# Narrower, more numerous PE warm-up matmuls, and a later place for the squared-norm row among the next batch's Gram matmuls

A Trainium2 kernel in raw Bass, reviewed for correctness before it was run.

## The reference

~~~python
import numpy as np
import jax
import jax.numpy as jnp
def _softmax(x, axis=-1):
    return jax.nn.softmax(x, axis=axis)
def _gelu(x):
    return jax.nn.gelu(x, approximate=True)
def _silu(x):
    return jax.nn.silu(x)
def _sigmoid(x):
    return jax.nn.sigmoid(x)
def _layernorm(x, axis=-1, eps=1e-05):
    m = jnp.mean(x, axis=axis, keepdims=True)
    v = jnp.var(x, axis=axis, keepdims=True)
    return (x - m) / jnp.sqrt(v + eps)
def _scatter_add(tgt, idx, src, axis=0):
    return tgt.at[idx].add(src)
def _segment_sum(src, seg, n):
    return jax.ops.segment_sum(src, seg, n)
kernel_name = 'mk_xattn_seq_d2_seqx_r8_6285d1'
def setup_inputs(seed: int=0):
    np.random.seed(seed)
    _w = jnp.asarray
    def _rec_inputs():
        import jax
        import jax.numpy as jnp
        _rk = jax.random.key(seed)
        x = 0.0002279 + 0.9999 * jax.random.normal(jax.random.fold_in(_rk, 1), (4, 256, 512), jnp.float32)
        _lenS = 256 - jax.random.randint(jax.random.fold_in(_rk, 7), (4,), 0, max(1, 256 // 4) + 1, jnp.int32)
        _lenS2 = 1601 - jax.random.randint(jax.random.fold_in(_rk, 8), (4,), 0, max(1, 1601 // 4) + 1, jnp.int32)
        _ctx_4096P = jax.random.normal(jax.random.fold_in(_rk, 11), (4, 16, 512), jnp.float32)
        _ctx_4096c = jax.random.dirichlet(jax.random.fold_in(_rk, 511), 0.3 * jnp.ones((16,), jnp.float32), (4, 1601))
        _ctx_4096t = jnp.einsum('bsk,bkd->bsd', _ctx_4096c, _ctx_4096P)
        _ctx_4096t = _ctx_4096t * jax.lax.rsqrt(jnp.mean(jnp.square(_ctx_4096t)) + 1e-12) * 0.953939
        ctx_4096 = -0.000702761 + 1.00443 * (_ctx_4096t + 0.3 * jax.random.normal(jax.random.fold_in(_rk, 611), (4, 1601, 512), jnp.float32))
        fside_BxSxS_0 = -0.000132966 + 0.0502041 * jax.random.normal(jax.random.fold_in(_rk, 12), (4, 256, 256), jnp.float32)
        return (x, ctx_4096, fside_BxSxS_0)
    x, ctx_4096, fside_BxSxS_0 = _rec_inputs()
    def _L0_xattn_setup():
        import jax, jax.numpy as jnp
        import numpy as np
        K = 8
        NUM_BLOCKS = 4
        SLOPE = 0.01
        def _lrelu(x):
            return jnp.where(x >= 0, x, SLOPE * x)
        def _knn_indices(xyz, k):
            sq = jnp.sum(xyz * xyz, axis=1)
            d2 = sq[:, :, None] + sq[:, None, :] - 2.0 * jnp.einsum('bdn,bdm->bnm', xyz, xyz)
            _, idx = jax.lax.top_k(-d2, k)
            return idx
        def _group_point(p, idx_t):
            return jnp.take_along_axis(p[:, :, None, :], idx_t, axis=3)
        key = jax.random.key(seed)
        k1, k2, k3, k4 = jax.random.split(key, 4)
        b, n, d = (4, 512, 64)
        xyz = jax.random.normal(k1, (b, 3, n), dtype=jnp.float32)
        points = jax.random.normal(k2, (b, d, n), dtype=jnp.float32)
        w_center = jax.random.normal(k3, (NUM_BLOCKS, d, d), dtype=jnp.float32) * 0.05
        w_neighbor = jax.random.normal(k4, (NUM_BLOCKS, d, d), dtype=jnp.float32) * 0.05
        return {'xyz': xyz, 'points': points, 'w_center': w_center, 'w_neighbor': w_neighbor}
    _L0_xattn_all = _L0_xattn_setup()
    _L0_xattn_in = {k: v for k, v in _L0_xattn_all.items() if k in ()}
    del _L0_xattn_all
    def _L1_xattn_setup():
        import jax, jax.numpy as jnp
        import numpy as np
        K = 8
        NUM_BLOCKS = 4
        SLOPE = 0.01
        def _lrelu(x):
            return jnp.where(x >= 0, x, SLOPE * x)
        def _knn_indices(xyz, k):
            sq = jnp.sum(xyz * xyz, axis=1)
            d2 = sq[:, :, None] + sq[:, None, :] - 2.0 * jnp.einsum('bdn,bdm->bnm', xyz, xyz)
            _, idx = jax.lax.top_k(-d2, k)
            return idx
        def _group_point(p, idx_t):
            return jnp.take_along_axis(p[:, :, None, :], idx_t, axis=3)
        key = jax.random.key(seed)
        k1, k2, k3, k4 = jax.random.split(key, 4)
        b, n, d = (4, 512, 64)
        xyz = jax.random.normal(k1, (b, 3, n), dtype=jnp.float32)
        points = jax.random.normal(k2, (b, d, n), dtype=jnp.float32)
        w_center = jax.random.normal(k3, (NUM_BLOCKS, d, d), dtype=jnp.float32) * 0.05
        w_neighbor = jax.random.normal(k4, (NUM_BLOCKS, d, d), dtype=jnp.float32) * 0.05
        return {'xyz': xyz, 'points': points, 'w_center': w_center, 'w_neighbor': w_neighbor}
    _L1_xattn_all = _L1_xattn_setup()
    _L1_xattn_in = {k: v for k, v in _L1_xattn_all.items() if k in ()}
    del _L1_xattn_all
    return {'x': x, 'ctx_4096': ctx_4096, 'fside_BxSxS_0': fside_BxSxS_0}
def reference(x, ctx_4096, fside_BxSxS_0):
    import jax
    import jax.numpy as jnp
    def _L0_xattn_ref(xyz, points, w_center, w_neighbor):
        import jax, jax.numpy as jnp
        import numpy as np
        K = 8
        NUM_BLOCKS = 4
        SLOPE = 0.01
        def _lrelu(x):
            return jnp.where(x >= 0, x, SLOPE * x)
        def _knn_indices(xyz, k):
            sq = jnp.sum(xyz * xyz, axis=1)
            d2 = sq[:, :, None] + sq[:, None, :] - 2.0 * jnp.einsum('bdn,bdm->bnm', xyz, xyz)
            _, idx = jax.lax.top_k(-d2, k)
            return idx
        def _group_point(p, idx_t):
            return jnp.take_along_axis(p[:, :, None, :], idx_t, axis=3)
        idx = _knn_indices(xyz, K)
        idx_t = jnp.transpose(idx, (0, 2, 1))[:, None, :, :]
        for i in range(NUM_BLOCKS):
            shortcut = points
            p = _lrelu(points)
            g = _group_point(p, idx_t)
            c = jnp.einsum('oi,bin->bon', w_center[i], p)
            gn = jnp.einsum('oi,bikn->bokn', w_neighbor[i], g)
            points = (c + gn.sum(axis=2)) / (K + 1.0) + shortcut
        return points
    def _L1_xattn_ref(xyz, points, w_center, w_neighbor):
        import jax, jax.numpy as jnp
        import numpy as np
        K = 8
        NUM_BLOCKS = 4
        SLOPE = 0.01
        def _lrelu(x):
            return jnp.where(x >= 0, x, SLOPE * x)
        def _knn_indices(xyz, k):
            sq = jnp.sum(xyz * xyz, axis=1)
            d2 = sq[:, :, None] + sq[:, None, :] - 2.0 * jnp.einsum('bdn,bdm->bnm', xyz, xyz)
            _, idx = jax.lax.top_k(-d2, k)
            return idx
        def _group_point(p, idx_t):
            return jnp.take_along_axis(p[:, :, None, :], idx_t, axis=3)
        idx = _knn_indices(xyz, K)
        idx_t = jnp.transpose(idx, (0, 2, 1))[:, None, :, :]
        for i in range(NUM_BLOCKS):
            shortcut = points
            p = _lrelu(points)
            g = _group_point(p, idx_t)
            c = jnp.einsum('oi,bin->bon', w_center[i], p)
            gn = jnp.einsum('oi,bikn->bokn', w_neighbor[i], g)
            points = (c + gn.sum(axis=2)) / (K + 1.0) + shortcut
        return points
    x = _L0_xattn_ref(ctx_4096, x, fside_BxSxS_0, fside_BxSxS_0)
    x = _L1_xattn_ref(ctx_4096, x, fside_BxSxS_0, fside_BxSxS_0)
    return x
_drawn_inputs = setup_inputs
def setup_inputs(seed=0):
    import zlib
    import numpy as np
    out = dict(_drawn_inputs(seed))
    spreads = {}
    factors = {}
    for name, (base, spread) in spreads.items():
        noise = np.random.default_rng([zlib.crc32(name.encode()), seed]).standard_normal(out[name].shape)
        drawn = base * np.exp(spread * noise) if base else spread * noise
        out[name] = jnp.asarray(drawn.astype(out[name].dtype))
    for name, factor in factors.items():
        out[name] = (out[name] * factor).astype(out[name].dtype)
    return out
~~~

## The kernel before

This version passed the check below.

~~~python
import concourse.bass as bass
from concourse import mybir
from contextlib import ExitStack
def knn_blocks_kernel(nc: bass.Bass, x: bass.AP, ctx_4096: bass.AP, fside: bass.AP, out: bass.AP):
    fp32 = mybir.dt.float32
    fp32r = mybir.dt.float32r
    bf16 = mybir.dt.bfloat16
    ALU = mybir.AluOpType
    ACT = mybir.ActivationFunctionType
    P = 128
    B, C, N = x.shape
    POINT_DIM = ctx_4096.shape[1]
    BLOCKS = fside.shape[0]
    LAYERS = 2 * BLOCKS
    K = 8
    SLOPE = 0.01
    CH = C // P
    NB = N // P
    KT = POINT_DIM // P
    HALF = P // 2
    LAST = KT * P + HALF
    WARM_UP = 7
    TAKEN = -3.4028234663852886e38
    CHUNKS = [range(0, 4), range(4, 8), range(8, KT)]
    LOADS = [(0, 1, 0), (1, 1, 0), (2, 2, 0), (4, 4, 1), (8, 4, 2)]
    assert KT == 12 and LAST == POINT_DIM - 1 and NB == 4 and CH == 2 and K == 8
    es = ExitStack()
    with es:
        def sb(name, shape, dt):
            return es.enter_context(nc.sbuf_tensor(name, shape, dt))
        def sem(name):
            return es.enter_context(nc.semaphore(name))
        points = sb("points", [P, KT, N], fp32)
        rest = sb("rest", [P, N], fp32)
        hi_lo = sb("hi_lo", [P, N], fp32r)
        lo_hi = sb("lo_hi", [P, N], fp32r)
        last_row = sb("last_row", [P, B, N], fp32)
        last_col = sb("last_col", [P, B, NB], fp32)
        gram = sb("gram", [P, NB, N], fp32)
        dist = sb("dist", [P, NB, N], fp32)
        half_diag = sb("half_diag", [P, N], fp32)
        diag_hi = sb("diag_hi", [P, N], fp32r)
        diag_lo = sb("diag_lo", [P, N], fp32r)
        half_sq = sb("half_sq", [P, NB], fp32)
        top8 = sb("top8", [P, NB, K], fp32)
        marked = sb("marked", [P, NB, N], fp32)
        nbr = sb("nbr", [P, NB, N], bf16)
        adj = sb("adj", [P, B, NB, N], fp32r)
        ident = sb("ident", [P, P], fp32)
        ident_b = sb("ident_b", [P, P], bf16)
        ones = sb("ones", [P, P], fp32r)
        warm = sb("warm", [P, N], bf16)
        eye_wide = sb("eye_wide", [P, 2 * N - P], fp32)
        w_raw = sb("w_raw", [P, BLOCKS, CH, C], fp32)
        w_t = sb("w_t", [P, BLOCKS, CH, C], fp32)
        state = sb("state", [P, B, CH, N], fp32)
        relu = sb("relu", [P, B, CH, N], fp32)
        y_hi = sb("y_hi", [P, 2, NB, C], fp32r)
        y_lo = sb("y_lo", [P, 2, NB, C], fp32r)
        bank = [es.enter_context(nc.psum_tensor(f"bank{i}", [P, N], fp32)) for i in range(8)]
        SQ_BANK, LOW_BANKS, TR_BANKS = 4, (5, 4), (4, 5)
        Y_BANKS = ((0, 1), (2, 3))
        OUT_BANKS = ((6, 7), (4, 5))
        FIRST_OUT_BANKS = ((6, 7), (6, 7))
        points_in = [sem(f"points_in_{n}") for n in range(len(LOADS))]
        rest_in = sem("rest_in")
        last_in = sem("last_in")
        w_in = sem("w_in")
        x_in = [sem(f"x_in_{b}") for b in range(B)]
        stored = sem("stored")
        eye_zeroed = sem("eye_zeroed")
        consts_ready = sem("consts_ready")
        warm_ready = sem("warm_ready")
        last_col_ready = sem("last_col_ready")
        rest_hi_ready = sem("rest_hi_ready")
        rest_ready = sem("rest_ready")
        w_turned = sem("w_turned")
        w_ready = sem("w_ready")
        chunk_used = sem("chunk_used")
        gram_done = sem("gram_done")
        gram_ready = sem("gram_ready")
        diag_ready = sem("diag_ready")
        diag_hi_ready = sem("diag_hi_ready")
        diag_split = sem("diag_split")
        sq_row_ready = sem("sq_row_ready")
        dist_ready = sem("dist_ready")
        low_turned = sem("low_turned")
        low_copied = sem("low_copied")
        marked_ready = sem("marked_ready")
        nbr_ready = sem("nbr_ready")
        nbr_turned = sem("nbr_turned")
        adj_ready = sem("adj_ready")
        relu_ready = sem("relu_ready")
        y_done = sem("y_done")
        y_hi_ready = sem("y_hi_ready")
        y_lo_ready = sem("y_lo_ready")
        out_done = sem("out_done")
        state_ready = sem("state_ready")
        block = es.enter_context(nc.Block())
        @block.sync
        def _(sp):
            def load_points(b, n):
                first, tiles, _ = LOADS[n]
                src = ctx_4096[b, 0:KT * P, :].rearrange("(p t) c -> p t c", t=KT)
                sp.dma_start(points[:, first:first + tiles, :], src[:, first:first + tiles, :])\
                  .then_inc(points_in[n], 16)
            def load_rest(b):
                for half in range(2):
                    sp.dma_start(rest[half * HALF:(half + 1) * HALF, :], ctx_4096[b, KT * P:LAST, :])\
                      .then_inc(rest_in, 16)
            for n in range(len(LOADS)):
                load_points(0, n)
            load_rest(0)
            sp.dma_start(w_raw[:, :, :, :], fside.rearrange("l (h p) i -> p l h i", p=P)).then_inc(w_in, 16)
            sp.dma_start(last_row[:, :, :], ctx_4096[:, LAST, :].partition_broadcast(P)).then_inc(last_in, 16)
            for b in range(B):
                sp.dma_start(state[:, b, :, :], x[b, :, :].rearrange("(h p) n -> p h n", p=P)).then_inc(x_in[b], 16)
            with sp.Fori(1, B) as b:
                for n, (_, _, chunk) in enumerate(LOADS):
                    if chunk < 2:
                        sp.wait_ge(chunk_used, b * 2 - 1 + chunk)
                    else:
                        sp.wait_ge(gram_done, b * NB)
                    load_points(b, n)
                load_rest(b)
            for b in range(B):
                for h in range(CH):
                    sp.wait_ge(state_ready, 2 * (B * (LAYERS - 1) + b) + h + 1)
                    sp.dma_start(out[b, h * P:(h + 1) * P, :], state[:, b, h, :]).then_inc(stored, 16)
            sp.wait_ge(stored, 16 * B * CH)
        @block.gpsimd
        def _(pool):
            pool.memset(ones[:, :].bitcast(fp32), 1.0).then_inc(consts_ready, 1)
            pool.memset(ident[:, :], 0.0).then_inc(eye_zeroed, 1)
            pool.memset(ident_b[:, :], 0.0).then_inc(eye_zeroed, 1)
            pool.memset(eye_wide[:, :], 0.0).then_inc(eye_zeroed, 1)
            pool.wait_ge(eye_zeroed, 3)
            for tile in (ident[:, :], ident_b[:, :], eye_wide[:, N - P:N]):
                pool.affine_select(out=tile, in_=tile, compare_op=ALU.not_equal, fill=1.0, base=0,
                                   pattern=[[-1, P]], channel_multiplier=1).then_inc(consts_ready, 1)
        @block.tensor
        def _(pe):
            def gram_rows(b, chunk, i, first_batch=False):
                for t in CHUNKS[chunk]:
                    if i == 0:
                        for n, (first, _, _) in enumerate(LOADS):
                            if first == t:
                                pe.wait_ge(points_in[n], 16 * (b + 1))
                    if t == 0 and not first_batch:
                        pe.wait_ge(gram_ready, b * NB - NB + i + 1)
                    mm = nc.tensor.matmul(bank[i][:, 0:N - i * P], points[:, t, i * P:(i + 1) * P],
                                          points[:, t, i * P:N], start=(t == 0), stop=False)
                if chunk == 2:
                    if i == 0:
                        pe.wait_ge(rest_ready, 2 * (b + 1))
                    for moving in (hi_lo, lo_hi):
                        mm = nc.tensor.matmul(bank[i][:, 0:N - i * P], hi_lo[:, i * P:(i + 1) * P],
                                              moving[:, i * P:N], start=False, stop=(moving is lo_hi))
                    mm.then_inc(gram_done, 1)
                elif i == NB - 1:
                    mm.then_inc(chunk_used, 1)
            def turn_weights(l):
                if l >= 2:
                    pe.wait_ge(w_ready, l - 1)
                for ih in range(CH):
                    for oh in range(CH):
                        mm = nc.tensor.transpose(bank[6 + l % 2][:, ih * C + oh * P:ih * C + (oh + 1) * P],
                                                 w_raw[:, l, oh, ih * P:(ih + 1) * P], ident[:, :])
                mm.then_inc(w_turned, 1)
            def square_row(b):
                pe.wait_ge(diag_split, b + 1)
                nc.tensor.matmul(bank[SQ_BANK][:, :], ones[:, :], diag_hi[:, :], start=True, stop=False)
                nc.tensor.matmul(bank[SQ_BANK][:, :], ones[:, :], diag_lo[:, :],
                                 start=False, stop=True).then_inc(sq_row_ready, 1)
            def turn_distances(b):
                pe.wait_ge(dist_ready, (b + 1) * NB)
                for i, at in ((1, 0), (2, P)):
                    for j in range(i):
                        mm = nc.tensor.transpose(bank[LOW_BANKS[0]][:, at + j * P:at + (j + 1) * P],
                                                 dist[:, j, i * P:(i + 1) * P], ident[:, :])
                mm.then_inc(low_turned, 1)
                for j in range(NB - 1):
                    mm = nc.tensor.transpose(bank[LOW_BANKS[1]][:, j * P:(j + 1) * P],
                                             dist[:, j, (NB - 1) * P:N], ident[:, :])
                mm.then_inc(low_turned, 1)
            def turn_neighbours(b):
                pe.wait_ge(nbr_ready, (b + 1) * NB)
                for g in range(2):
                    pair = bank[TR_BANKS[g]][:, :].bitcast(bf16)
                    for jj in range(2):
                        for i in range(NB):
                            mm = nc.tensor.transpose(pair[:, jj * N + i * P:jj * N + (i + 1) * P],
                                                     nbr[:, i, (2 * g + jj) * P:(2 * g + jj + 1) * P], ident_b[:, :])
                    mm.then_inc(nbr_turned, 1)
            def y_step(s, w, b):
                pe.wait_ge(relu_ready, s + 1)
                for q in range(NB):
                    dst = bank[Y_BANKS[b % 2][q // 2]][:, (q % 2) * C:(q % 2 + 1) * C]
                    for h in range(CH):
                        mm = nc.tensor.matmul(dst, relu[:, b, h, q * P:(q + 1) * P], w_t[:, w, h, :],
                                              start=(h == 0), stop=(h == CH - 1))
                    if q % 2:
                        mm.then_inc(y_done, 1)
            def out_step(s, b, banks):
                for h in range(CH):
                    for q in range(NB):
                        if h == 0 and q % 2 == 0:
                            pe.wait_ge(y_lo_ready, 2 * s + q // 2 + 1)
                        for part in (y_hi, y_lo):
                            mm = nc.tensor.matmul(bank[banks[h]][:, :], part[:, b % 2, q, h * P:(h + 1) * P],
                                                  adj[:, b, q, :], start=(q == 0 and part is y_hi),
                                                  stop=(q == NB - 1 and part is y_lo))
                    mm.then_inc(out_done, 1)
            pe.wait_ge(warm_ready, 1)
            for _ in range(WARM_UP):
                nc.tensor.matmul(bank[7][:, :], warm[:, 0:P], warm[:, :], start=True, stop=True)
            pe.wait_ge(consts_ready, 4)
            for i in range(NB):
                gram_rows(0, 0, i, first_batch=True)
            for i in range(NB):
                gram_rows(0, 1, i, first_batch=True)
            pe.wait_ge(w_in, 16)
            turn_weights(0)
            turn_weights(1)
            gram_rows(0, 2, 0, first_batch=True)
            turn_weights(2)
            turn_weights(3)
            for i in range(1, NB):
                gram_rows(0, 2, i, first_batch=True)
            with pe.Fori(0, B - 1) as before:
                gram_rows(before + 1, 0, 0)
                square_row(before)
                for i in range(1, NB):
                    gram_rows(before + 1, 0, i)
                turn_distances(before)
                for i in range(NB):
                    gram_rows(before + 1, 1, i)
                gram_rows(before + 1, 2, 0)
                turn_neighbours(before)
                for i in range(1, NB):
                    gram_rows(before + 1, 2, i)
                pe.wait_ge(adj_ready, 2 * before + 2)
            pe.wait_ge(w_ready, BLOCKS)
            pe.wait_ge(gram_ready, (B - 1) * NB + 2)
            y_step(0, 0, 0)
            square_row(B - 1)
            pe.wait_ge(gram_ready, B * NB)
            y_step(1, 0, 1)
            turn_distances(B - 1)
            out_step(0, 0, FIRST_OUT_BANKS[0])
            y_step(2, 0, 2)
            pe.wait_ge(state_ready, 2)
            out_step(1, 1, FIRST_OUT_BANKS[1])
            y_step(3, 0, 3)
            pe.wait_ge(state_ready, 4)
            out_step(2, 2, FIRST_OUT_BANKS[0])
            turn_neighbours(B - 1)
            with pe.Fori(1, LAYERS) as l:
                for b in range(B):
                    y_step(l * B + b, l % BLOCKS, b)
                    if b == 0:
                        pe.wait_ge(adj_ready, 2 * B)
                    pe.wait_ge(state_ready, 2 * (l * B + b) - 2 * 2)
                    out_step(l * B + b - 1, (b - 1) % B, OUT_BANKS[(b - 1) % 2])
            pe.wait_ge(state_ready, 2 * (LAYERS * B - 2))
            out_step(LAYERS * B - 1, B - 1, OUT_BANKS[1])
        @block.scalar
        def _(act):
            def rest_high(b, first_batch=False):
                act.wait_ge(rest_in, 32 * (b + 1))
                if not first_batch:
                    act.wait_ge(gram_done, b * NB)
                for half, tile in enumerate((hi_lo, lo_hi)):
                    at = slice(half * HALF, (half + 1) * HALF)
                    nc.scalar.copy(tile[at, :], rest[at, :]).then_inc(rest_hi_ready, 1)
            def copy_low(b):
                act.wait_ge(low_turned, 2 * b + 1)
                nc.scalar.copy(dist[:, 1, 0:P], bank[LOW_BANKS[0]][:, 0:P]).then_inc(low_copied, 1)
                nc.scalar.copy(dist[:, 2, 0:2 * P], bank[LOW_BANKS[0]][:, P:3 * P]).then_inc(low_copied, 1)
                act.wait_ge(low_turned, 2 * b + 2)
                nc.scalar.copy(dist[:, 3, 0:3 * P], bank[LOW_BANKS[1]][:, 0:3 * P]).then_inc(low_copied, 1)
            def copy_adj(b):
                for g in range(2):
                    act.wait_ge(nbr_turned, 2 * b + g + 1)
                    nc.scalar.copy(adj[:, b, 2 * g:2 * g + 2, :],
                                   bank[TR_BANKS[g]][:, :].bitcast(bf16).rearrange("p (j n) -> p j n", j=2))\
                        .then_inc(adj_ready, 1)
            def y_high(s, b):
                for g in range(2):
                    act.wait_ge(y_done, 2 * s + g + 1)
                    nc.scalar.copy(y_hi[:, b % 2, 2 * g:2 * g + 2, :],
                                   bank[Y_BANKS[b % 2][g]][:, :].rearrange("p (q o) -> p q o", q=2))\
                        .then_inc(y_hi_ready, 1)
            rest_high(0, first_batch=True)
            for l in range(BLOCKS):
                act.wait_ge(w_turned, l + 1)
                nc.scalar.copy(w_t[:, l, :, :], bank[6 + l % 2][:, :].rearrange("p (h o) -> p h o", h=CH))\
                    .then_inc(w_ready, 1)
            with act.Fori(0, B - 1) as b:
                rest_high(b + 1)
                copy_low(b)
                copy_adj(b)
            y_high(0, 0)
            y_high(1, 1)
            copy_low(B - 1)
            y_high(2, 2)
            y_high(3, 3)
            copy_adj(B - 1)
            with act.Fori(1, LAYERS) as l:
                for b in range(B):
                    y_high(l * B + b, b)
        @block.vector
        def _(dve):
            def make_relu(b):
                nc.vector.scalar_tensor_tensor(relu[:, b, :, :], state[:, b, :, :], SLOPE, state[:, b, :, :],
                                               op0=ALU.mult, op1=ALU.max).then_inc(relu_ready, 1)
            def last_columns():
                for b in range(B):
                    for i in range(NB):
                        nc.vector.scalar_tensor_tensor(marked[:, b, i * P:(i + 1) * P], last_row[:, b, i * P:(i + 1) * P], 1.0, ident[:, :],
                                                       op0=ALU.mult, op1=ALU.mult,
                                                       accum_out=last_col[:, b, i:i + 1]).then_inc(last_col_ready, 1)
            def rest_low(b):
                for half, (high, low) in enumerate(((hi_lo, lo_hi), (lo_hi, hi_lo))):
                    at = slice(half * HALF, (half + 1) * HALF)
                    dve.wait_ge(rest_hi_ready, 2 * b + half + 1)
                    nc.vector.tensor_tensor(low[at, :], rest[at, :], high[at, :].bitcast(fp32), ALU.subtract)\
                        .then_inc(rest_ready, 1)
            def gram_and_diagonals(b):
                for i in range(NB):
                    dve.wait_ge(gram_done, b * NB + i + 1)
                    nc.vector.scalar_tensor_tensor(gram[:, i, i * P:N], last_row[:, b, i * P:N], last_col[:, b, i:i + 1],
                                                   bank[i][:, 0:N - i * P], op0=ALU.mult, op1=ALU.add)\
                        .then_inc(gram_ready, 1)
                    dve.wait_ge(gram_ready, b * NB + i + 1)
                    nc.vector.scalar_tensor_tensor(half_diag[:, i * P:(i + 1) * P], gram[:, i, i * P:(i + 1) * P], -0.5,
                                                   ident[:, :], op0=ALU.mult, op1=ALU.mult,
                                                   accum_out=half_sq[:, i:i + 1]).then_inc(diag_ready, 1)
                dve.wait_ge(diag_ready, b * NB + NB)
                nc.vector.tensor_copy(diag_hi[:, :], half_diag[:, :]).then_inc(diag_hi_ready, 1)
                dve.wait_ge(diag_hi_ready, b + 1)
                nc.vector.tensor_tensor(diag_lo[:, :], half_diag[:, :], diag_hi[:, :].bitcast(fp32), ALU.subtract)\
                    .then_inc(diag_split, 1)
            def distances(b):
                dve.wait_ge(sq_row_ready, b + 1)
                for i in range(NB):
                    nc.vector.scalar_tensor_tensor(dist[:, i, i * P:N], bank[SQ_BANK][:, i * P:N], half_sq[:, i:i + 1],
                                                   gram[:, i, i * P:N], op0=ALU.add, op1=ALU.add)\
                        .then_inc(dist_ready, 1)
                dve.drain()
            def neighbours(b, i):
                nc.vector.max(top8[:, i, :], dist[:, i, :])
                dve.drain()
                nc.vector.match_replace(marked[:, i, :], top8[:, i, :], dist[:, i, :], TAKEN).then_inc(marked_ready, 1)
                if i < NB - 1:
                    dve.wait_ge(low_copied, b * (NB - 1) + i + 1)
                dve.wait_ge(marked_ready, b * NB + i + 1)
                nc.vector.scalar_tensor_tensor(nbr[:, i, :], marked[:, i, :], TAKEN,
                                               eye_wide[:, N - (i + 1) * P:2 * N - (i + 1) * P],
                                               op0=ALU.is_equal, op1=ALU.add).then_inc(nbr_ready, 1)
            def y_low(s, b):
                for g in range(2):
                    dve.wait_ge(y_hi_ready, 2 * s + g + 1)
                    nc.vector.tensor_tensor(y_lo[:, b % 2, 2 * g:2 * g + 2, :],
                                            bank[Y_BANKS[b % 2][g]][:, :].rearrange("p (q o) -> p q o", q=2),
                                            y_hi[:, b % 2, 2 * g:2 * g + 2, :].bitcast(fp32),
                                            ALU.subtract).then_inc(y_lo_ready, 1)
            def update(s, b, banks):
                for h in range(CH):
                    dve.wait_ge(out_done, 2 * s + h + 1)
                    nc.vector.scalar_tensor_tensor(state[:, b, h, :], bank[banks[h]][:, :], 1.0 / (K + 1),
                                                   state[:, b, h, :], op0=ALU.mult, op1=ALU.add)\
                        .then_inc(state_ready, 1)
            def update_and_relu(s, b, banks):
                update(s, b, banks)
                dve.wait_ge(state_ready, 2 * s + 2)
                make_relu(b)
            nc.vector.memset(warm[:, :], 1.0).then_inc(warm_ready, 1)
            rest_low(0)
            dve.wait_ge(consts_ready, 4)
            dve.wait_ge(last_in, 16)
            last_columns()
            for b in range(B):
                dve.wait_ge(x_in[b], 16)
                make_relu(b)
            dve.wait_ge(last_col_ready, B * NB)
            with dve.Fori(0, B - 1) as b:
                gram_and_diagonals(b)
                rest_low(b + 1)
                distances(b)
                for i in range(NB):
                    neighbours(b, i)
            gram_and_diagonals(B - 1)
            y_low(0, 0)
            distances(B - 1)
            y_low(1, 1)
            neighbours(B - 1, 0)
            neighbours(B - 1, 1)
            update_and_relu(0, 0, FIRST_OUT_BANKS[0])
            y_low(2, 2)
            neighbours(B - 1, 2)
            update_and_relu(1, 1, FIRST_OUT_BANKS[1])
            y_low(3, 3)
            neighbours(B - 1, 3)
            update_and_relu(2, 2, FIRST_OUT_BANKS[0])
            with dve.Fori(1, LAYERS) as l:
                for b in range(B):
                    y_low(l * B + b, b)
                    update_and_relu(l * B + b - 1, (b - 1) % B, OUT_BANKS[(b - 1) % 2])
            update(LAYERS * B - 1, B - 1, OUT_BANKS[1])
_INS = ['x', 'ctx_4096', 'fside_BxSxS_0']
_OUTS = [((4, 256, 512), 'float32')]
def kernel(**inputs):
    import numpy as _np
    import concourse.bacc as _bacc
    from concourse import mybir as _mybir
    from concourse.bass_utils import run_bass_kernel_spmd as _run
    nc = _bacc.Bacc("TRN2", target_bir_lowering=False, num_devices=1)
    arrays, args = {}, []
    for name in _INS:
        a = _np.ascontiguousarray(inputs[name])
        arrays[f"in_{name}_dram"] = a
        args.append(nc.dram_tensor(f"in_{name}_dram", a.shape, _mybir.dt.from_np(a.dtype), kind="ExternalInput").ap())
    for i, (shape, dtype) in enumerate(_OUTS):
        dt = _mybir.dt.from_np(_np.dtype(dtype))
        args.append(nc.dram_tensor(f"out_{i}_dram", shape, dt, kind="ExternalOutput").ap())
    knn_blocks_kernel(nc, *args)
    r = _run(nc, [arrays], core_ids=[0])
    return r.results[0]["out_0_dram"]
~~~

## The change

The warm-up is re-cut from 7 matmuls of 512 columns to 24 of 128 columns, so the `warm` tile shrinks to [128, 128] and its memset gets shorter. Inside the batch loop, TensorE now issues two row blocks of the next batch's Gram matrix, instead of one, before it stops for `diag_split`. That gives VectorE more time to finish the diagonals and their hi/lo split while TensorE has useful work. The arithmetic of every output stays the same.

~~~diff
--- before.py
+++ after.py
@@ -18,9 +18,9 @@
     NB = N // P
     KT = POINT_DIM // P
     HALF = P // 2
     LAST = KT * P + HALF
-    WARM_UP = 7
+    WARM_UP = 24
     TAKEN = -3.4028234663852886e38
     CHUNKS = [range(0, 4), range(4, 8), range(8, KT)]
     LOADS = [(0, 1, 0), (1, 1, 0), (2, 2, 0), (4, 4, 1), (8, 4, 2)]
     assert KT == 12 and LAST == POINT_DIM - 1 and NB == 4 and CH == 2 and K == 8
@@ -48,9 +48,9 @@
         adj = sb("adj", [P, B, NB, N], fp32r)
         ident = sb("ident", [P, P], fp32)
         ident_b = sb("ident_b", [P, P], bf16)
         ones = sb("ones", [P, P], fp32r)
-        warm = sb("warm", [P, N], bf16)
+        warm = sb("warm", [P, P], bf16)
         eye_wide = sb("eye_wide", [P, 2 * N - P], fp32)
         w_raw = sb("w_raw", [P, BLOCKS, CH, C], fp32)
         w_t = sb("w_t", [P, BLOCKS, CH, C], fp32)
         state = sb("state", [P, B, CH, N], fp32)
@@ -212,9 +212,9 @@
                                                   stop=(q == NB - 1 and part is y_lo))
                     mm.then_inc(out_done, 1)
             pe.wait_ge(warm_ready, 1)
             for _ in range(WARM_UP):
-                nc.tensor.matmul(bank[7][:, :], warm[:, 0:P], warm[:, :], start=True, stop=True)
+                nc.tensor.matmul(bank[7][:, 0:P], warm[:, :], warm[:, :], start=True, stop=True)
             pe.wait_ge(consts_ready, 4)
             for i in range(NB):
                 gram_rows(0, 0, i, first_batch=True)
             for i in range(NB):
@@ -227,11 +227,12 @@
             turn_weights(3)
             for i in range(1, NB):
                 gram_rows(0, 2, i, first_batch=True)
             with pe.Fori(0, B - 1) as before:
-                gram_rows(before + 1, 0, 0)
+                for i in range(2):
+                    gram_rows(before + 1, 0, i)
                 square_row(before)
-                for i in range(1, NB):
+                for i in range(2, NB):
                     gram_rows(before + 1, 0, i)
                 turn_distances(before)
                 for i in range(NB):
                     gram_rows(before + 1, 1, i)
~~~

## The check

The check is the build for the chip, then a run in the instruction-level simulator with its race detector on. The run must end, and the outputs must be finite and agree with the reference within bounds. The ways it can end:

A. it passes
B. a data race: two accesses to the same memory (SBUF, PSUM or DRAM) that nothing orders, a PSUM bank conflict among them
C. a semaphore race: a wait that different increments can meet, or an increment or clear that is not ordered with a wait and can change what the wait sees
D. deadlock or hang: instructions wait on each other for ever, whether the build finds the cycle, the simulator stops, or the run times out
E. NaN or inf turns up in an output or on the way
F. wrong values: finite, but they differ from the reference by more than the check allows
G. a read of memory that was never written or still holds another tile's data, or an access out of bounds
H. the build refuses the kernel: no space, an operand or instruction that the hardware rules do not allow, or a check of the builder such as low-precision accumulation
I. the chip stops the program with an error

## The review, before the run

The riskiest edit is the moved `square_row(before)`. `gram_rows(before + 1, 0, 1)` used to run behind `pe.wait_ge(diag_split, b + 1)`, which implied that the whole of `gram_and_diagonals(before)` had finished. It now runs ahead of that wait, so it needs its own ordering.

**Bank 1, the write that moved earlier.** The last reader is VectorE's `scalar_tensor_tensor(gram[:, i, i * P:N], ..., bank[i][:, 0:N - i * P], ...)` with i = 1, which increments `gram_ready`. For b = before + 1 the PE wait `b * NB - NB + i + 1` becomes 4·before + 2. The i = 1 read makes exactly that count: trip 0 needs 2, trip 1 needs 6, trip 2 needs 10. The diagonal op after it reads `gram` in SBUF and leaves the bank alone. VectorE also waits on each `gram_ready` value before going on, so the counts arrive in order. The overwrite is ordered without help from `diag_split`.

**Banks 2 and 3.** They still come after `square_row`, with their own waits for 4·before + 3 and + 4.

**Deadlock.** `gram_and_diagonals(before)` waits for `gram_done` up to 4·before + 4, which PE signalled in the previous trip or the prologue. It also waits on VectorE's own semaphores. Nothing in it needs `square_row(before)`, so `gram_ready` reaches 4·before + 2 before PE has to go further. `rest_low(before + 1)` needs `rest_hi_ready`, hence `gram_done` for batch `before` and `rest_in` for batch `before + 1`; the sync engine's load behind that `rest_in` waits only for `chunk_used` and `gram_done` of batch `before`, which are also in the past. No cycle forms.

**Points.** The `points_in` waits sit under `if i == 0`, and block 0 is still first, so tiles 0 to 3 have landed before block 1 reads them. `chunk_used` still fires at `i == NB - 1`, after all four blocks. The sync engine's thresholds `b * 2 - 1 + chunk` see the same sequence. Chunk 2 still waits on `gram_done`.

**Bank 4.** `square_row` writes it. The previous trip's neighbour transposes there are drained by `pe.wait_ge(adj_ready, 2 * before + 2)` at the loop end. `turn_distances` rewrites it after `dist_ready` reaches 4·(before + 1), when all four reads of the row are complete. `turn_neighbours` follows `nbr_ready`, which covers all three `low_copied` counts. None of this moved relative to its waits.

**diag_hi and diag_lo.** VectorE rewrites them in the next batch, after `distances(b)` waited on `sq_row_ready`. A later `square_row` only delays that wait.

**Open accumulation groups.** Blocks 0 and 1 are now both open while `square_row` runs. They are in banks 0 and 1 and the row is in bank 4. The Trainium skill's PSUM page limits the clearing done by a group's first matmul to the bank it writes, so no partial sum is lost.

**Warm-up.** The memset covers all of the [128, 128] tile and signals `warm_ready`, which PE awaits. Both operands and `bank[7][:, 0:P]` are 128 × 128, so shapes agree and the output fits one bank. No engine reads the result. `turn_weights(1)` later writes all four 128-column slots of bank 7, so columns 128 to 511, no longer touched by the warm-up, are not read unwritten. Bank 6 already works this way with no warm-up write at all. Only its memset and these matmuls use `warm`, each as `warm[:, :]`, so no leftover index into its old 512 columns exists.

**Space and alignment.** The tile falls from 1024 to 256 bytes per partition, so later tensors move down with alignment intact.

**Numerics.** Each bank receives the same matmuls in the same t order, and the square row is the same pair of matmuls. Values are unchanged.

**Tail.** The last batch's `square_row(B - 1)` and the layer loop are untouched.

The place that deserves the least trust is the bank 1 overwrite, which lost the broad `diag_split` cover. Its own `gram_ready` threshold closes it exactly.

A 96%, B 1%, C 0.5%, D 1%, E 0.2%, F 0.5%, G 0.3%, H 0.4%, I 0.1%.

Forecast: A.

## The result

The version passed the check.

## Which parts matter

Each of these was run through the same check:

- the change without its part at lines 22 to 22 (from `WARM_UP = 7`) of the kernel before: passed the check
- the change without its part at lines 52 to 52 (from `warm = sb("warm", [P, N], bf16)`) of the kernel before: was refused by the build ("AssertionError: matmul output partition dimension mismatch: expected 512 (lhsT free dimension), but got 128 /   line 428, in kernel: knn_blocks_kernel(nc, *args) /   line 141, in knn_blocks_kernel: @block.tensor")
- the change without its part at lines 216 to 216 (from `nc.tensor.matmul(bank[7][:, :], warm[:, 0:P], warm[:, :], start=True, `) of the kernel before: was refused by the build ("AssertionError: matmul output free dimension mismatch: expected 128 (rhs free dimension), but got 512 /   line 428, in kernel: knn_blocks_kernel(nc, *args) /   line 141, in knn_blocks_kernel: @block.tensor")

## Why

The version passed, so every access below was ordered, or at least raised no report, in the run with the race detector on.

**Bank 1, the write that moved ahead of a wait.** Inside `pe.Fori(0, B - 1)`, block 1 of the next batch now runs before `square_row(before)`. It therefore runs before `pe.wait_ge(diag_split, b + 1)`. In the old order that wait stood in front of blocks 1 to 3 and implied that VectorE had finished `gram_and_diagonals(before)`.

Block 1 also has its own guard, `pe.wait_ge(gram_ready, b * NB - NB + i + 1)`. With b = before + 1 and i = 1 the threshold is 4·before + 2. The reader of bank 1 is the `scalar_tensor_tensor` that writes `gram[:, i, i * P:N]` with i = 1. Its increment is the one that brings `gram_ready` to 4·before + 2, so the counts are 2, 6 and 10 over the three trips. The diagonal op that follows reads `gram` in SBUF and not the bank.

Two slips here would have mattered; both are not run.
- Without `+ i`, block 1 would wait only for bank 0's read and could overwrite bank 1 under VectorE. The old order would have hidden that behind `diag_split`.
- If the second loop had been `range(3, NB)`, block 2 would lose its chunk 0 and its `start=True`. Its later chunks would then not begin a fresh sum.

**No cycle.** In code order PE reaches block 1's `gram_ready` wait first, then `diag_split`. VectorE supplies both from batch `before`. From PE, `gram_and_diagonals(before)` needs only `gram_done` up to 4·before + 4, which PE signalled in the prologue or in the previous trip. VectorE asks for that batch's `sq_row_ready` count only later, in `distances(b)`.

**Bank 4.** `square_row` still follows the previous trip's `pe.wait_ge(adj_ready, 2 * before + 2)`, which covers the copy out of the neighbour transposes. `turn_distances` still waits for `dist_ready`, that is, for all four reads of the square row. Blocks 0 and 1 hold open groups in banks 0 and 1, and the row goes to bank 4, so no group restarts another.

**Points buffer.** Block 0 still comes first, and it carries the `points_in` waits. `chunk_used` still fires on block 3, so the sync engine sees the same counts.

**Warm-up.** `warm`, both operands and `bank[7][:, 0:P]` agree at 128 by 128. Nothing reads the result, and `turn_weights(1)` later writes all four 128-column slots of bank 7.

The part runs show that the tile and the matmul line belong together.
- With the old 512-column tile, `warm[:, :]` as the stationary operand gave "expected 512 (lhsT free dimension), but got 128".
- With the old matmul line and the new tile, the build said "expected 128 (rhs free dimension), but got 512".
- With the old count of 7 and everything else new, the check passed, so 24 is not needed for correctness.

**What the evidence does not settle.** The move of `square_row` was not run apart from the warm-up edit. The old order passed with the old warm-up, and the new order passed with the new tile at both counts. That the `gram_ready` wait alone protects bank 1 is read from the code; a run without it is not shown. No timing is shown, so whether either edit saves time is open.

## On a chip

The pass does not show that the warm-up does its job. The Trainium skill's TensorE page says that the array clock is released after roughly 3.4 µs of sustained activity in a free-running window; by its cold start-to-start gaps, weight loads not counted, 24 matmuls of 128 columns last about 2.6 µs, against about 3.0 µs for the old 7 of 512. Whether the clock is up when the Gram matmuls start needs a run on the chip.

## The review in hindsight

The forecast of A was right. The deciding step was to see that block 1 had lost the broad cover of `diag_split`, and then to evaluate its own wait: "For b = before + 1 the PE wait `b * NB - NB + i + 1` becomes 4·before + 2. The i = 1 read makes exactly that count". That matched the write to one particular reader over all three trips.

The deadlock check asked whether VectorE needs batch `before`'s square row before it can raise that batch's `gram_ready`, and the code shows that it does not. The warm-up shapes were checked as a set, and the two refused part runs confirm that the tile and the matmul line agree only together.

No step of the review is contradicted by the runs.

## What to carry to other kernels

When work is moved ahead of a wait, list what that wait was covering by implication. For each buffer the moved work writes, find another wait and compute its threshold against the last reader's increment on every trip. For each buffer it reads, find the wait that covers the producer. When a tile is narrowed, check every slice of it and change the output slice with it: here the tile or the matmul line changed alone was refused by the build.
